# A change to a kernel

A Trainium2 kernel in Tile for eight cores. Each change is traced through the code before it is run; then its result is given, and at the end why.

## The inputs

From the reference program:

~~~python
kernel_name = 'mk_adaln_d1_jaxref_r4_70e246'
_drawn_inputs = setup_float32
def setup_float32(seed: int=0):
    np.random.seed(seed)
    _w = jnp.asarray
    def _L0_attn_setup():
        import jax, jax.numpy as jnp
        import numpy as np
        N_HEADS = 16
        D_MODEL = 256
        SEQ_LEN = 512
        BATCH = 4
        key = jax.random.key(0)
        k1, k2, k3 = jax.random.split(key, 3)
        std = 1.0 / np.sqrt(D_MODEL)
        x = jax.random.normal(k1, (BATCH, SEQ_LEN, D_MODEL), dtype=jnp.float32)
        w_qkv = std * jax.random.normal(k2, (D_MODEL, 3 * D_MODEL), dtype=jnp.float32)
        w_o = std * jax.random.normal(k3, (D_MODEL, D_MODEL), dtype=jnp.float32)
        return {'x': x, 'w_qkv': w_qkv, 'w_o': w_o}
    _L0_attn_in = _L0_attn_setup()
    def _L0_ffn_setup():
        import jax, jax.numpy as jnp
        import numpy as np
        N_EXPERTS = 8
        TOP_K = 2
        D_MODEL = 256
        HIDDEN = 1024
        ROUTED_H = 256
        BATCH, SEQ = (2, 1024)
        key = jax.random.key(0)
        ks = jax.random.split(key, 8)
        std = 0.02
        return {'x': jax.random.normal(ks[0], (BATCH, SEQ, D_MODEL), dtype=jnp.float32), 'w12': std * jax.random.normal(ks[1], (N_EXPERTS, 2 * ROUTED_H, D_MODEL), dtype=jnp.float32), 'w3': std * jax.random.normal(ks[2], (N_EXPERTS, D_MODEL, ROUTED_H), dtype=jnp.float32), 'shared_w1': std * jax.random.normal(ks[3], (HIDDEN, D_MODEL), dtype=jnp.float32), 'shared_w2': std * jax.random.normal(ks[4], (HIDDEN, D_MODEL), dtype=jnp.float32), 'shared_w3': std * jax.random.normal(ks[5], (D_MODEL, HIDDEN), dtype=jnp.float32), 'router_w': std * jax.random.normal(ks[6], (N_EXPERTS, D_MODEL), dtype=jnp.float32), 'expert_bias': jnp.zeros((N_EXPERTS,), dtype=jnp.float32)}
    _L0_ffn_in = _L0_ffn_setup()
    _L0_c = _w((lambda *s: np.random.randn(*s).astype(np.float32) * 0.05)(8, 256))
    _L0_wmod = _w((lambda *s: np.random.randn(*s).astype(np.float32) * 0.05)(256, 6 * 256) * 256 ** (-0.5))
    _d = {'L0_attn_x': _L0_attn_in['x'], 'L0_attn_w_qkv': _L0_attn_in['w_qkv'], 'L0_attn_w_o': _L0_attn_in['w_o'], 'L0_ffn_w12': _L0_ffn_in['w12'], 'L0_ffn_w3': _L0_ffn_in['w3'], 'L0_ffn_shared_w1': _L0_ffn_in['shared_w1'], 'L0_ffn_shared_w2': _L0_ffn_in['shared_w2'], 'L0_ffn_shared_w3': _L0_ffn_in['shared_w3'], 'L0_ffn_router_w': _L0_ffn_in['router_w'], 'L0_ffn_expert_bias': _L0_ffn_in['expert_bias'], 'L0_c': _L0_c, 'L0_wmod': _L0_wmod}
    _x0 = _d['L0_attn_x']
    _d['L0_attn_x'] = jax.random.normal(jax.random.fold_in(jax.random.key(0), 1), (8, 1024, 256), dtype=_x0.dtype)
    del _x0
    return _d
def setup_float32(seed=0):
    import zlib
    import numpy as np
    out = dict(_drawn_inputs(seed))
    spreads = {'L0_ffn_expert_bias': (0.0, 0.8)}
    factors = {'L0_ffn_w12': 8.0,
     'L0_ffn_w3': 8.0,
     'L0_ffn_shared_w1': 6.794,
     'L0_ffn_shared_w2': 6.728,
     'L0_ffn_shared_w3': 6.709,
     'L0_ffn_router_w': 8.0}
    for name, (base, spread) in spreads.items():
        noise = np.random.default_rng([zlib.crc32(name.encode()), seed]).standard_normal(out[name].shape)
        drawn = base * np.exp(spread * noise) if base else spread * noise
        out[name] = jnp.asarray(drawn.astype(out[name].dtype))
    for name, factor in factors.items():
        out[name] = (out[name] * factor).astype(out[name].dtype)
    return out
def setup_inputs():
    return {k: jnp.asarray(v).astype(jnp.bfloat16) for k, v in setup_float32(0).items()}
~~~

## The kernel

This version passes the check below.

~~~python
from concourse import mybir
import concourse.bass as bass
BF = mybir.dt.bfloat16
F32 = mybir.dt.float32
U32 = mybir.dt.uint32
ALU = mybir.AluOpType
AF = mybir.ActivationFunctionType
AX = mybir.AxisListType
CORES = ("core_a", "core_b", "hbm")
W = 2304
def input_shard_spec():
    return {
        "L0_attn_x": (CORES, None, None),
        "L0_c": (CORES, None),
        "L0_ffn_w12": (CORES, None, None),
        "L0_ffn_w3": (CORES, None, None),
        "L0_ffn_shared_w1": (CORES, None),
        "L0_ffn_shared_w2": (CORES, None),
        "L0_ffn_shared_w3": (None, CORES),
    }
def kernel(tc, ins, outs):
    nc = tc.nc
    out = outs[0]
    x_d = ins["L0_attn_x"]
    c_d = ins["L0_c"]
    wqkv_d, wo_d = ins["L0_attn_w_qkv"], ins["L0_attn_w_o"]
    w12_d, w3_d = ins["L0_ffn_w12"], ins["L0_ffn_w3"]
    s1_d, s2_d, s3_d = ins["L0_ffn_shared_w1"], ins["L0_ffn_shared_w2"], ins["L0_ffn_shared_w3"]
    rw_d, eb_d, wmod_d = ins["L0_ffn_router_w"], ins["L0_ffn_expert_bias"], ins["L0_wmod"]
    V, S, G, T = nc.vector, nc.scalar, nc.gpsimd, nc.tensor
    ALLC = [list(range(8))]
    with tc.sbuf_pool(name="const", bufs=1) as cp, tc.sbuf_pool(name="work", bufs=3) as wp, \
            tc.sbuf_pool(name="pt", bufs=5) as ptp, tc.sbuf_pool(name="hb", bufs=3) as hbp, \
            tc.tile_pool(name="dram", bufs=1, space=bass.MemoryType.DRAM) as dp, \
            tc.psum_pool(name="ps_sc", bufs=2) as ps_sc, tc.psum_pool(name="ps_o", bufs=1) as ps_o, \
            tc.psum_pool(name="ps_m", bufs=3) as ps_m, \
            tc.manual_schedule(engines={mybir.EngineType.PE, mybir.EngineType.Activation, mybir.EngineType.Pool, mybir.EngineType.DVE}):
        x_sb = cp.tile([128, 8, 256], BF, name="x_sb")
        xv = x_d[0, :, :].rearrange("(t p) d -> p t d", p=128)
        cT = cp.tile([128, 2], BF, name="cT")
        wmod = cp.tile([128, 2, 1536], BF, name="wmod")
        wmv = wmod_d[:, :].rearrange("(k p) n -> p k n", p=128)
        wqkv = cp.tile([128, 2, 16, 48], BF, name="wqkv")
        wn = cp.tile([128, 4, 256], BF, name="wn")
        wn3 = cp.tile([128, 2, 256], BF, name="wn3")
        ws1 = cp.tile([128, 256], BF, name="ws1")
        ws2 = cp.tile([128, 256], BF, name="ws2")
        ws3 = cp.tile([128, 2, 128], BF, name="ws3")
        rw = cp.tile([8, 256], BF, name="rw")
        eb = cp.tile([128, 8], BF, name="eb")
        wo = cp.tile([128, 2, 256], BF, name="wo")
        nc.sync.dma_start(out=x_sb[:, 0:2, :], in_=xv[:, 0:2, :])
        nc.scalar.dma_start(out=cT[:], in_=c_d[0, :].rearrange("(k p) -> p k", p=128))
        nc.sync.dma_start(out=x_sb[:, 2:8, :], in_=xv[:, 2:8, :])
        nc.scalar.dma_start(out=wmod[:, :, 0:512], in_=wmv[:, :, 0:512])
        nc.sync.dma_start(out=wqkv[:], in_=wqkv_d[:, :].rearrange("(k p) (h c) -> p k h c", p=128, h=16))
        nc.sync.dma_start(out=wn[:], in_=w12_d[0, :, :].rearrange("(a p) d -> p a d", p=128))
        nc.sync.dma_start(out=wn3[:], in_=w3_d[0, :, :].rearrange("(a p) d -> p a d", p=128))
        nc.sync.dma_start(out=ws1[:], in_=s1_d[:, :])
        nc.sync.dma_start(out=ws2[:], in_=s2_d[:, :])
        nc.sync.dma_start(out=ws3[:], in_=s3_d[:, :].rearrange("(a p) h -> p a h", p=128))
        nc.sync.dma_start(out=wmod[:, :, 512:1536], in_=wmv[:, :, 512:1536])
        nc.sync.dma_start(out=wo[:], in_=wo_d[:, :].rearrange("(k p) n -> p k n", p=128))
        nc.sync.dma_start(out=rw[:], in_=rw_d[:, :])
        nc.sync.dma_start(out=eb[:], in_=eb_d[:].partition_broadcast(128))
        warm = cp.tile([128, 512], BF, name="warm")
        V.memset(warm[:], 0.0)
        neghalf = cp.tile([128, 2], F32, name="neghalf")
        G.memset(neghalf[:], -0.5)
        ident = cp.tile([128, 128], BF, name="ident")
        G.affine_select(out=ident[:], in_=warm[:, 0:128], pattern=[[-1, 128]], base=0, channel_multiplier=1,
                        compare_op=ALU.not_equal, fill=1.0)
        tload = cp.tile([128, 1], F32, name="tload")
        S.activation(tload[:], warm[:, 0:1], AF.Exp)
        z = cp.tile([128, 8, 256], BF, name="z")
        hT = cp.tile([128, 2, 1024], BF, name="hT", tag="hT")
        wqp = cp.tile([128, 2, 16, 32], BF, name="wqp")
        wkp = cp.tile([128, 2, 16, 32], BF, name="wkp")
        VO = cp.tile([128, 8, 16, 17], BF, name="VO")
        QT = cp.tile([128, 4, 1024], BF, name="QT", tag="QT")
        KT = cp.tile([128, 4, 1024], BF, name="KT")
        AT = cp.tile([128, 2, 1024], BF, name="AT")
        x1 = cp.tile([128, 8, 256], F32, name="x1")
        h2T = cp.tile([128, 2, 1024], BF, name="h2T")
        modc = cp.tile([128, 8], F32, name="modc")
        gabs = cp.tile([128, 512], F32, name="gabs")
        gbc = cp.tile([128, 512], BF, name="gbc")
        wsh = cp.tile([128, W], BF, name="wsh")
        wall = cp.tile([128, 8, W], BF, name="wall")
        gB = [cp.tile([128, 8, 256], BF, name=f"gB{i}") for i in range(2)]
        g_d = dp.tile([4, 8, 256], BF, name="g_d")
        identf = cp.tile([128, 128], F32, name="identf")
        iota8 = cp.tile([128, 2, 8], F32, name="iota8")
        pwm = ps_m.tile([128, 512], F32, name="pwm", tag="m")
        for _ in range(18):
            T.matmul(pwm[:], warm[:, 0:128], warm[:], start=True, stop=True)
        sF = cp.tile([128, 2], F32, name="sF")
        S.activation(sF[:], cT[:], AF.Exp, scale=-1.0)
        for k in range(2):
            S.copy(wqp[:, k, :, 0:16], wqkv[:, k, :, 0:16])
            S.mul(wqp[:, k, :, 16:32], wqkv[:, k, :, 0:16], -1.0)
            S.copy(wkp[:, k, :, 0:16], wqkv[:, k, :, 16:32])
            S.mul(wkp[:, k, :, 16:32], wqkv[:, k, :, 16:32], -1.0)
        V.tensor_scalar_add(sF[:], sF[:], 1.0)
        V.reciprocal(sF[:], sF[:])
        V.tensor_tensor(out=sF[:], in0=sF[:], in1=cT[:], op=ALU.mult)
        sT = cp.tile([128, 2, 2], BF, name="sT")
        V.tensor_copy(sT[:, 0, :], sF[:])
        V.tensor_tensor(out=sT[:, 1, :], in0=sF[:], in1=sT[:, 0, :], op=ALU.subtract)
        def mod_cols(cols, base):
            pm = ps_m.tile([128, 512], F32, name="pm", tag="m")
            for i, col in enumerate(cols):
                for k in range(2):
                    T.matmul(pm[:, i:i + 1], wmod[:, k, col:col + 128], sT[:, 0, k:k + 1], start=(k == 0), stop=(k == 1))
            V.tensor_copy(modc[:, base:base + 2], pm[:, 0:2])
            V.tensor_scalar_add(modc[:, base + 2:base + 4], pm[:, 2:4], 1.0)
        def ln_stats(src, tp):
            mv = wp.tile([128, 2, 2], F32, name="mv", bufs=4)
            for u in range(2):
                st = wp.tile([128, 6], F32, name="st")
                V.bn_stats(out=st[:], in_=src[:, 2 * tp + u, :])
                V.bn_aggr(out=mv[:, u, :], in_=st[:])
            rs = wp.tile([128, 2], F32, name="rs", bufs=4)
            G.tensor_scalar(out=rs[:], in0=mv[:, :, 1], scalar1=1e-5, scalar2=None, op0=ALU.add)
            G.tensor_tensor(out=rs[:], in0=rs[:], in1=neghalf[:], op=ALU.pow)
            return mv, rs
        lns = {}
        def ln1(tp):
            mv, rs = lns[tp]
            for u in range(2):
                t = 2 * tp + u
                V.tensor_scalar(out=z[:, t, :], in0=x_sb[:, t, :], scalar1=mv[:, u, 0:1], scalar2=rs[:, u:u + 1],
                                op0=ALU.subtract, op1=ALU.mult)
        def proj(b, first):
            ts = slice(256 * b, 256 * b + 256)
            pt = ps_m.tile([128, 2, 256], BF, name="pt", tag="m")
            for u in range(2):
                for k in range(2):
                    T.transpose(pt[:, k, 128 * u:128 * u + 128], z[:, 2 * b + u, 128 * k:128 * k + 128], ident[:])
            for k in range(2):
                V.tensor_scalar(out=hT[:, k, ts], in0=pt[:, k, :], scalar1=modc[:, 2 + k:3 + k],
                                scalar2=modc[:, k:k + 1], op0=ALU.mult, op1=ALU.add)
            yield 330, 1000
            for g in range(4):
                pq = ps_m.tile([128, 2, 256], F32, name="pq", tag="m")
                for i, wsrc in enumerate((wqp, wkp)):
                    for k in range(2):
                        T.matmul(pq[:, i, :], wsrc[:, k, 4 * g:4 * g + 4, :].rearrange("p h c -> p (h c)"),
                                 hT[:, k, ts], start=(k == 0), stop=(k == 1))
                V.tensor_copy(QT[:, g, ts], pq[:, 0, :])
                if b < 2:
                    S.copy(KT[:, g, ts], pq[:, 1, :])
                else:
                    V.tensor_copy(KT[:, g, ts], pq[:, 1, :])
                yield 525, 0
                if g == 0:
                    pv = ps_m.tile([128, 2, 16, 16], F32, name="pv", tag="m")
                    for u in range(2):
                        t = 2 * b + u
                        for k in range(2):
                            T.matmul(pv[:, u], hT[:, k, 128 * t:128 * t + 128], wqkv[:, k, :, 32:48],
                                     start=(k == 0), stop=(k == 1))
                    V.tensor_copy(VO[:, 2 * b:2 * b + 2, :, 0:16].rearrange("p t h c -> p (t h) c"),
                                  pv[:].rearrange("p t h c -> p (t h) c"))
                    yield 525, 0
        lns[0] = ln_stats(x_sb, 0)
        lns[1] = ln_stats(x_sb, 1)
        mod_cols([0, 128, 256, 384], 0)
        ln1(0)
        pj = proj(0, True)
        next(pj)
        lns[2] = ln_stats(x_sb, 2)
        next(pj)
        G.memset(VO[:, :, :, 16:17], 1.0)
        ln1(1)
        next(pj)
        G.tensor_copy(identf[:], ident[:])
        for e in range(8):
            G.memset(iota8[:, :, e:e + 1], float(e))
        def weights():
            blocks = []
            for k in range(2):
                for a in range(4):
                    blocks.append((wn[:, a, 128 * k:128 * k + 128], 512 * k + 128 * a))
            for hc in range(2):
                for a in range(2):
                    blocks.append((wn3[:, a, 128 * hc:128 * hc + 128], 1024 + 256 * hc + 128 * a))
            for k in range(2):
                blocks.append((ws1[:, 128 * k:128 * k + 128], 1536 + 128 * k))
            for k in range(2):
                blocks.append((ws2[:, 128 * k:128 * k + 128], 1792 + 128 * k))
            for a in range(2):
                blocks.append((ws3[:, a, :], 2048 + 128 * a))
            for q in range(0, 18, 4):
                nb = min(4, 18 - q)
                pw = ps_m.tile([128, 512], BF, name="pwt", tag="m")
                for i in range(nb):
                    T.transpose(pw[:, 128 * i:128 * i + 128], blocks[q + i][0], ident[:])
                c0 = blocks[q][1]
                if q % 8:
                    V.tensor_copy(wsh[:, c0:c0 + 128 * nb], pw[:, 0:128 * nb])
                else:
                    S.copy(wsh[:, c0:c0 + 128 * nb], pw[:, 0:128 * nb])
                yield 330, 0
            with tc.collective(replica_groups=ALLC, shared_outs=[wall[:]], sems=1) as cc:
                cc.remote_dma_broadcast_einops(wall[:], wsh[:], remote_sem=cc.sems[0], repeat="R p f -> S p R f")
                cc.wait_inc(cc.sems[0], 16, acquire=[wall[:]])
        gb2 = cp.tile([128, 256], BF, name="gb2")
        rwT = cp.tile([128, 2, 8], BF, name="rwT")
        def gating():
            mod_cols([768, 896, 1024, 1152], 4)
            sB = cp.tile([128, 2, 2, 128], BF, name="sB")
            V.tensor_copy(sB[:].rearrange("p a k n -> p (a k) n"),
                          sT[:].rearrange("p a (k o) -> p (a k) o", o=1).to_broadcast([128, 4, 128]))
            yield 250, 600
            pg = ps_m.tile([128, 512], F32, name="pg", tag="m")
            for i, col in enumerate([512, 1280]):
                for q in range(4):
                    T.matmul(pg[:, 256 * i:256 * i + 256], sB[:, q // 2, q % 2, :], wmod[:, q % 2, col:col + 256],
                             start=(q == 0), stop=(q == 3))
            sg = cp.tile([128, 512], F32, name="sg")
            V.tensor_scalar(out=sg[:], in0=pg[:], scalar1=0.0, scalar2=2.0, op0=ALU.is_ge, op1=ALU.mult)
            S.activation(gabs[:], pg[:], AF.Abs)
            yield 1300, 0
            V.tensor_scalar_max(gabs[:], gabs[:], 0.25)
            V.scalar_tensor_tensor(out=gbc[:], in0=sg[:], scalar=-1.0, in1=gabs[:], op0=ALU.add, op1=ALU.mult)
            V.tensor_tensor(out=wo[:], in0=wo[:], in1=gbc[:, None, 0:256].to_broadcast([128, 2, 256]), op=ALU.mult)
            V.tensor_scalar_mul(gb2[:], gbc[:, 256:512], 0.5)
            yield 0, 0
            pr = ps_m.tile([128, 2, 8], BF, name="pr", tag="m")
            for k in range(2):
                T.transpose(pr[:, k, :], rw[:, 128 * k:128 * k + 128], ident[0:8, 0:8])
            V.tensor_copy(rwT[:], pr[:])
            yield 100, 0
        def fold():
            for r in range(8):
                G.tensor_tensor(out=wall[:, r, 2048:2304], in0=wall[:, r, 2048:2304], in1=gb2[:], op=ALU.mult)
                yield
            for r in range(8):
                for i in range(2):
                    c0 = 1024 + 256 * i
                    G.tensor_tensor(out=wall[:, r, c0:c0 + 256], in0=wall[:, r, c0:c0 + 256], in1=gb2[:], op=ALU.mult)
                    yield
        steps = [(b, g, ktp, jp) for b in range(4) for g in range(4) for ktp in range(b + 1) for jp in range(2)]
        tiles, po, ats = {}, {}, {}
        def qk(s):
            b, g, ktp, jp = s
            diag = ktp == b
            sc = ps_sc.tile([128, 2, 512], F32, name="sc", tag="sc")
            for kk in range(2):
                kt = 2 * ktp + kk
                q0 = 256 * b + (128 if diag and kk else 0)
                n = 256 * b + 256 - q0
                for jj in range(2):
                    j = 2 * jp + jj
                    T.matmul(sc[:, jj, 256 * kk:256 * kk + n], KT[32 * j:32 * j + 32, g, 128 * kt:128 * kt + 128],
                             QT[32 * j:32 * j + 32, g, q0:q0 + n], start=True, stop=True)
            ncol = 384 if diag else 512
            p = ptp.tile([128, 2, 512], BF, name="ptile", tag="pt")
            S.activation(p[:, :, 0:ncol], sc[:, :, 0:ncol], AF.Exp, scale=1.0 / 32.0)
            if diag:
                pd = p[:].rearrange("p j (a c) -> p j a c", c=256)[:, :, :, 0:128]
                G.affine_select(out=pd, in_=pd, pattern=[[0, 2], [0, 2], [1, 128]],
                                base=0, channel_multiplier=-1, compare_op=ALU.is_ge, fill=0.0)
            tiles[s] = p
        def pv(s):
            b, g, ktp, jp = s
            diag = ktp == b
            first = ktp == 0 and jp == 0
            if first:
                po[b, g] = ps_o.tile([128, 2, 4, 17], F32, name="po", tag="o")
                if g == 0:
                    ats[b] = wp.tile([128, 2, 256], BF, name="at")
            o, p = po[b, g], tiles.pop(s)
            for kk in range(2):
                kt = 2 * ktp + kk
                for jj in range(2):
                    j = 2 * jp + jj
                    for u in range(2):
                        if diag and kk and u == 0:
                            continue
                        c0 = 256 * kk + (128 * u if not (diag and kk) else 0)
                        T.matmul(o[:, u, j, :], p[:, jj, c0:c0 + 128], VO[:, kt, 4 * g + j, :],
                                 start=first, stop=(kt == 2 * b + u), skip_group_check=True)
                        first = False
            if ktp == b and jp == 1:
                at = ats[b]
                rc = wp.tile([128, 2, 4], F32, name="rc")
                V.reciprocal(rc[:], o[:, :, :, 16])
                V.tensor_tensor(out=at[:, :, 64 * g:64 * g + 64].rearrange("p u (j d) -> p u j d", j=4),
                                in0=o[:, :, :, 0:16],
                                in1=rc[:].rearrange("p u (j o) -> p u j o", o=1).to_broadcast([128, 2, 4, 16]),
                                op=ALU.mult)
        def post(b):
            at = ats[b]
            cs = slice(256 * b, 256 * b + 256)
            yield 0, 900
            pa = ps_m.tile([128, 2, 256], BF, name="pa", tag="m")
            for u in range(2):
                for k in range(2):
                    T.transpose(pa[:, k, 128 * u:128 * u + 128], at[:, u, 128 * k:128 * k + 128], ident[:])
            V.tensor_copy(AT[:, :, cs], pa[:])
            yield 330, 1000
            pw = ps_m.tile([128, 2, 256], F32, name="pw", tag="m")
            for u in range(2):
                t = 2 * b + u
                for k in range(2):
                    T.matmul(pw[:, u, :], AT[:, k, 128 * t:128 * t + 128], wo[:, k, :], start=(k == 0), stop=(k == 1))
            V.tensor_tensor(out=x1[:, 2 * b:2 * b + 2, :], in0=pw[:], in1=x_sb[:, 2 * b:2 * b + 2, :], op=ALU.add)
            mv, rs = ln_stats(x1, b)
            yield 650, 3300
            zf = wp.tile([128, 2, 256], F32, name="zf", bufs=2)
            for u in range(2):
                V.tensor_scalar(out=zf[:, u, :], in0=x1[:, 2 * b + u, :], scalar1=mv[:, u, 0:1], scalar2=rs[:, u:u + 1],
                                op0=ALU.subtract, op1=ALU.mult)
            yield 0, 700
            pt = ps_m.tile([128, 2, 256], F32, name="ptf", tag="m")
            for u in range(2):
                for k in range(2):
                    T.transpose(pt[:, k, 128 * u:128 * u + 128], zf[:, u, 128 * k:128 * k + 128], identf[:])
            h2f = wp.tile([128, 2, 256], F32, name="h2f", bufs=2)
            h2l = wp.tile([128, 2, 256], BF, name="h2l", bufs=2)
            for k in range(2):
                V.tensor_scalar(out=h2f[:, k, :], in0=pt[:, k, :], scalar1=modc[:, 6 + k:7 + k],
                                scalar2=modc[:, 4 + k:5 + k], op0=ALU.mult, op1=ALU.add)
            V.tensor_copy(h2T[:, :, cs], h2f[:])
            G.tensor_tensor(out=h2l[:], in0=h2f[:], in1=h2T[:, :, cs], op=ALU.subtract)
            bulk.append(ffn(b, 0))
            yield 660, 3000
            pl = ps_m.tile([128, 2, 8], F32, name="pl", tag="m")
            for u in range(2):
                for q in range(4):
                    src = h2T[:, q % 2, 256 * b + 128 * u:256 * b + 128 * u + 128] if q < 2 else h2l[:, q % 2, 128 * u:128 * u + 128]
                    T.matmul(pl[:, u, :], src, rwT[:, q % 2, :], start=(q == 0), stop=(q == 3))
            sc8 = wp.tile([128, 2, 8], F32, name="sc8")
            S.activation(sc8[:], pl[:], AF.Tanh, scale=0.5)
            yield 270, 600
            V.tensor_scalar(out=sc8[:], in0=sc8[:], scalar1=0.5, scalar2=0.5, op0=ALU.mult, op1=ALU.add)
            bi = wp.tile([128, 2, 8], F32, name="bi")
            V.tensor_tensor(out=bi[:], in0=sc8[:], in1=eb[:, None, :].to_broadcast([128, 2, 8]), op=ALU.add)
            mx = wp.tile([128, 2, 8], F32, name="mx")
            ix = wp.tile([128, 2, 8], U32, name="ix")
            for u in range(2):
                V.max_with_indices(out_max=mx[:, u, :], out_indices=ix[:, u, :], in_=bi[:, u, :])
            ixf = wp.tile([128, 2, 2], F32, name="ixf")
            V.tensor_copy(ixf[:], ix[:, :, 0:2])
            m0 = wp.tile([128, 2, 8], F32, name="m0")
            m1 = wp.tile([128, 2, 8], F32, name="m1")
            V.tensor_tensor(out=m0[:], in0=iota8[:], in1=ixf[:, :, 0:1].to_broadcast([128, 2, 8]), op=ALU.is_equal)
            V.tensor_tensor(out=m1[:], in0=iota8[:], in1=ixf[:, :, 1:2].to_broadcast([128, 2, 8]), op=ALU.is_equal)
            V.tensor_tensor(out=m0[:], in0=m0[:], in1=m1[:], op=ALU.add)
            ga = wp.tile([128, 2, 8], BF, name="ga")
            V.tensor_tensor(out=ga[:], in0=m0[:], in1=sc8[:], op=ALU.mult)
            yield 0, 2200
            pgt = ps_m.tile([8, 256], BF, name="pgt", tag="m")
            for u in range(2):
                T.transpose(pgt[:, 128 * u:128 * u + 128], ga[:, u, :], ident[:])
            gT = wp.tile([8, 256], BF, name="gT")
            V.tensor_copy(gT[:], pgt[:])
            if b < 3:
                nc.sync.dma_start(out=g_d[b, :, :], in_=gT[:])
                nc.sync.dma_start(out=gB[b % 2][:], in_=g_d[b, :, :].partition_broadcast(128))
                yield 100, 5000
            else:
                yield 100, 400
                for e in range(0, 8, 2):
                    pgb = ps_m.tile([128, 2, 256], F32, name="pgb", tag="m")
                    for i in range(2):
                        T.matmul(pgb[:, i, :], ident[0:8, e + i:e + i + 1].to_broadcast([8, 128]), gT[:], start=True, stop=True)
                    S.copy(gB[b % 2][:, e:e + 2, :], pgb[:])
                    yield 270, 0
            bulk.append(ffn(b, 1))
            bulk.append(ffn(b, 2))
        mine = cp.tile([128, 8, 256], BF, name="mine")
        every = cp.tile([128, 4, 8, 512], BF, name="every")
        xgs = {}
        def send(py, b, u0, u1):
            ts = slice(2 * b + u0, 2 * b + u1)
            cs = slice(256 * u0, 256 * u1)
            V.tensor_tensor(out=mine[:, ts, :], in0=py[:, u0:u1, :], in1=x1[:, ts, :], op=ALU.add)
            with tc.collective(replica_groups=ALLC, shared_outs=[every[:, b, :, cs]], sems=1) as cc:
                cc.remote_dma_broadcast_einops(every[:, b, :, cs], mine[:, ts, :].rearrange("p t d -> p (t d)"),
                                               remote_sem=cc.sems[0], repeat="R p f -> S p R f")
                cc.wait_inc(cc.sems[0], 16, acquire=[every[:, b, :, cs]])
            for r in range(8):
                nc.sync.dma_start(out=out[r, 256 * b + 128 * u0:256 * b + 128 * u1, :].rearrange("(t p) d -> p t d", p=128),
                                  in_=every[:, b, r, cs].rearrange("p (t d) -> p t d", t=u1 - u0))
        def ffn(b, kind):
            cs = slice(256 * b, 256 * b + 256)
            hh = hbp.tile([128, 8, 256], BF, name="hh8", bufs=2)
            def gated(r):
                xg = hbp.tile([128, 2, 256], BF, name="xg", bufs=4)
                G.tensor_tensor(out=xg[:], in0=h2T[:, :, cs], in1=gB[b % 2][:, None, r, :].to_broadcast([128, 2, 256]),
                                op=ALU.mult)
                xgs[b, r] = xg
            if kind == 1:
                gated(0)
                gated(1)
            def cols_of(n):
                if kind:
                    r, i = 4 * (kind - 1) + n // 2, n % 2
                    if i == 0 and r + 2 < 8:
                        gated(r + 2)
                    return r, [[512 * k + 256 * h + 128 * i for k in range(2)] for h in range(2)], xgs[b, r]
                return n, [[1536 + 256 * h + 128 * k for k in range(2)] for h in range(2)], h2T[:, :, cs]
            def first_layer(ph, n):
                r, cols, second = cols_of(n)
                for h in range(2):
                    for k in range(2):
                        T.matmul(ph[:, h, :], wall[:, r, cols[h][k]:cols[h][k] + 128], h2T[:, k, cs] if h == 0 else second[:, k, :],
                                 start=(k == 0), stop=(k == 1))
            n = 0
            while n < 8:
                if st["tail"] and n % 2 == 0:
                    ph = ps_sc.tile([128, 2, 2, 256], F32, name="ph2", tag="sc")
                    first_layer(ph[:, 0], n)
                    first_layer(ph[:, 1], n + 1)
                    sl = hbp.tile([128, 2, 256], BF, name="sl", bufs=2)
                    S.activation(sl[:], ph[:, :, 0, :], AF.Silu)
                    V.scalar_tensor_tensor(out=hh[:, n:n + 2, :], in0=sl[:], scalar=2.0, in1=ph[:, :, 1, :], op0=ALU.mult, op1=ALU.mult)
                    n += 2
                    yield 1050, 0
                    continue
                ph = ps_m.tile([128, 2, 256], F32, name="ph", tag="m")
                first_layer(ph, n)
                th = hbp.tile([128, 256], BF, name="th")
                S.activation(th[:], ph[:, 0, :], AF.Tanh, scale=0.5)
                uu = hbp.tile([128, 256], BF, name="uu")
                V.scalar_tensor_tensor(out=uu[:], in0=th[:], scalar=1.0, in1=ph[:, 0, :], op0=ALU.add, op1=ALU.mult)
                V.tensor_tensor(out=hh[:, n, :], in0=uu[:], in1=ph[:, 1, :], op=ALU.mult)
                n += 1
                yield 525, 0
            def out_part():
                py = ps_m.tile([128, 2, 256], F32, name="py", tag="m")
                for u in range(2):
                    if u and kind == 2 and b == 3:
                        py = ps_m.tile([128, 2, 256], F32, name="py", tag="m")
                    out_u(py, u)
                    yield 1050, 0
                ts = slice(2 * b, 2 * b + 2)
                if kind < 2:
                    V.tensor_tensor(out=x1[:, ts, :], in0=py[:], in1=x1[:, ts, :], op=ALU.add)
                elif b < 3:
                    send(py, b, 0, 2)
            def out_u(py, u):
                for n in range(8):
                    w = wall[:, n, 2048:2304]
                    if kind:
                        r, i = 4 * (kind - 1) + n // 2, n % 2
                        w = wall[:, r, 1024 + 256 * i:1280 + 256 * i]
                    T.matmul(py[:, u, :], hh[:, n, 128 * u:128 * u + 128], w, start=(n == 0), stop=(n == 7))
                if kind == 2 and b == 3:
                    send(py, b, u, u + 1)
            outq.append([2, out_part()])
        from collections import deque
        chain, bulk, poolq, outq = deque(), deque(), deque(), deque()
        st = dict(tail=False, now=0.0, acc=0.0, ready=0.0)
        def step_chain():
            try:
                cost, delay = next(chain[0])
            except StopIteration:
                chain.popleft()
                cost, delay = 0, 0
            st["now"] += cost
            st["acc"] -= cost
            st["ready"] = st["now"] + delay
        def step_bulk():
            q = bulk
            if outq and (outq[0][0] <= 0 or not bulk):
                q = outq
            try:
                cost, _ = next(q[0] if q is bulk else q[0][1])
                if q is bulk and outq:
                    outq[0][0] -= 1
            except StopIteration:
                q.popleft()
                cost = 0
            st["now"] += cost
            st["acc"] -= cost
        def fill(budget):
            st["acc"] += budget
            while st["acc"] > 0:
                if chain and st["ready"] <= st["now"]:
                    step_chain()
                elif bulk or outq:
                    step_bulk()
                else:
                    st["now"] += st["acc"]
                    st["acc"] = 0.0
        def finish(gen, q, step):
            while gen in q:
                step()
        wgen = weights()
        for _ in wgen:
            pass
        gens = {b: proj(b, False) for b in range(1, 4)}
        for _ in pj:
            pass
        def ln_rest():
            ln1(2)
            lns[3] = ln_stats(x_sb, 3)
            yield 0, 1300
            ln1(3)
        chain.append(gens[1])
        chain.append(gating())
        chain.append(ln_rest())
        n = len(steps)
        qk(steps[0])
        qk(steps[1])
        for i in range(n):
            b = steps[i][0]
            if i + 2 < n:
                b2 = steps[i + 2][0]
                if b2 != steps[i + 1][0]:
                    finish(gens[b2], chain, step_chain)
                qk(steps[i + 2])
            if i >= 1:
                pv(steps[i - 1])
                if steps[i][0] != steps[i - 1][0]:
                    pb = steps[i - 1][0]
                    if pb == 0:
                        poolq.append(fold())
                    chain.append(post(pb))
                    if pb + 2 < 4:
                        chain.append(gens[pb + 2])
            if poolq:
                try:
                    next(poolq[0])
                except StopIteration:
                    poolq.popleft()
            st["now"] += 600
            fill((1300, 1050, 850, 420)[b])
        pv(steps[n - 1])
        chain.append(post(3))
        st["tail"] = True
        while chain or bulk or outq:
            if chain and (st["ready"] <= st["now"] or not (bulk or outq)):
                step_chain()
            else:
                step_bulk()
~~~

## The check

Each version is built for the chip and then run in the instruction-level simulator with its race detector on. The run must end, and the outputs must be finite and agree with the reference within bounds. A version can fail by a data race, a semaphore race, a deadlock, NaN or inf, wrong values, a read of memory that it has not written, or a refusal by the build. The simulator fills memory that was never written with NaN and refuses most reads of bytes that still belong to an earlier tile. Tile gives a tile its slot at its first write; tiles of one tag take their slots in the order in which the code first writes them, while other ready work may be reordered; a deadlock over slots is found when the kernel is built. The race detector takes semaphore waits and drains, with what follows from them, as order. Queue order serves between TensorE's matmuls and transposes, except in the row-tile case below; on another engine it does not order a compute instruction's write after an earlier compute instruction's read, whatever the distance. It also counts as data races, when nothing orders them, two engines on one PSUM bank and 32-partition quadrant, reads included; two matmuls from different row tiles of one tiling mode into one bank and quadrant; and two Pool instructions in which different Q7 cores both read or both write the same 16 partitions, the cores being counted from each operand's start partition. A wait on an engine's compute instruction covers its earlier compute instructions. Most reads of SBUF or PSUM bytes last written under another tensor's name are refused, padding included.

## Change 1, to the kernel above

~~~diff
--- before.py
+++ after.py
@@ -125,6 +125,7 @@
             G.tensor_tensor(out=rs[:], in0=rs[:], in1=neghalf[:], op=ALU.pow)
             return mv, rs
         lns = {}
+        mqk = cp.tile([128, 2, 4, 4], F32, name="mqk")
         def ln1(tp):
             mv, rs = lns[tp]
             for u in range(2):
@@ -138,8 +139,11 @@
                 for k in range(2):
                     T.transpose(pt[:, k, 128 * u:128 * u + 128], z[:, 2 * b + u, 128 * k:128 * k + 128], ident[:])
             for k in range(2):
-                V.tensor_scalar(out=hT[:, k, ts], in0=pt[:, k, :], scalar1=modc[:, 2 + k:3 + k],
-                                scalar2=modc[:, k:k + 1], op0=ALU.mult, op1=ALU.add)
+                if first:
+                    V.tensor_scalar(out=hT[:, k, ts], in0=pt[:, k, :], scalar1=modc[:, 2 + k:3 + k],
+                                    scalar2=modc[:, k:k + 1], op0=ALU.mult, op1=ALU.add)
+                else:
+                    S.activation(hT[:, k, ts], pt[:, k, :], AF.Identity, scale=modc[:, 2 + k:3 + k], bias=modc[:, k:k + 1])
             yield 330, 1000
             for g in range(4):
                 pq = ps_m.tile([128, 2, 256], F32, name="pq", tag="m")
@@ -147,11 +151,9 @@
                     for k in range(2):
                         T.matmul(pq[:, i, :], wsrc[:, k, 4 * g:4 * g + 4, :].rearrange("p h c -> p (h c)"),
                                  hT[:, k, ts], start=(k == 0), stop=(k == 1))
-                V.tensor_copy(QT[:, g, ts], pq[:, 0, :])
-                if b < 2:
-                    S.copy(KT[:, g, ts], pq[:, 1, :])
-                else:
-                    V.tensor_copy(KT[:, g, ts], pq[:, 1, :])
+                for i, dst in enumerate((QT, KT)):
+                    V.tensor_scalar(out=dst[:, g, ts], in0=pq[:, i, :], scalar1=1.0, scalar2=None, op0=ALU.mult, op1=ALU.max,
+                                    accum_out=mqk[:, i, g, b:b + 1])
                 yield 525, 0
                 if g == 0:
                     pv = ps_m.tile([128, 2, 16, 16], F32, name="pv", tag="m")
@@ -160,8 +162,8 @@
                         for k in range(2):
                             T.matmul(pv[:, u], hT[:, k, 128 * t:128 * t + 128], wqkv[:, k, :, 32:48],
                                      start=(k == 0), stop=(k == 1))
-                    V.tensor_copy(VO[:, 2 * b:2 * b + 2, :, 0:16].rearrange("p t h c -> p (t h) c"),
-                                  pv[:].rearrange("p t h c -> p (t h) c"))
+                    S.copy(VO[:, 2 * b:2 * b + 2, :, 0:16].rearrange("p t h c -> p (t h) c"),
+                           pv[:].rearrange("p t h c -> p (t h) c"))
                     yield 525, 0
         lns[0] = ln_stats(x_sb, 0)
         lns[1] = ln_stats(x_sb, 1)
@@ -269,7 +271,7 @@
             first = ktp == 0 and jp == 0
             if first:
                 po[b, g] = ps_o.tile([128, 2, 4, 17], F32, name="po", tag="o")
-                if g == 0:
+                if g == 0 and b not in ats:
                     ats[b] = wp.tile([128, 2, 256], BF, name="at")
             o, p = po[b, g], tiles.pop(s)
             for kk in range(2):
@@ -502,35 +504,85 @@
             yield 0, 1300
             ln1(3)
         chain.append(gens[1])
+        chain.append(ln_rest())
+        chain.append(gens[2])
+        chain.append(gens[3])
+        def need_max():
+            mr = cp.tile([128, 8], F32, name="mr")
+            V.tensor_reduce(out=mr[:], in_=mqk[:].rearrange("p i g b -> p (i g) b"), axis=AX.X, op=ALU.max)
+            pm = ps_m.tile([128, 512], F32, name="pmx", tag="m")
+            pn = ps_m.tile([128, 512], F32, name="pnx", tag="m")
+            for i, p in enumerate((pm, pn)):
+                for g in range(4):
+                    T.matmul(p[0:1, 128 * g:128 * g + 128], mr[:, 4 * i + g:4 * i + g + 1], identf[:], start=True, stop=True)
+            hm = cp.tile([1, 2, 16], F32, name="hm")
+            for i, p in enumerate((pm, pn)):
+                V.tensor_reduce(out=hm[:, i, :], in_=p[0:1, :].rearrange("p (h c) -> p h c", c=32), axis=AX.X, op=ALU.max)
+            V.tensor_tensor(out=hm[:, 0, :], in0=hm[:, 0, :], in1=hm[:, 1, :], op=ALU.mult)
+            fl = cp.tile([1, 2], F32, name="fl")
+            V.tensor_reduce(out=fl[:, 0:1], in_=hm[:, 0, :], axis=AX.X, op=ALU.max)
+            fi = cp.tile([1, 1], mybir.dt.int32, name="fi")
+            V.tensor_scalar(out=fi[:], in0=fl[:, 0:1], scalar1=60.0, scalar2=None, op0=ALU.is_ge)
+            return nc.values_load(fi[0:1, 0:1], min_val=0, max_val=1)
+        def shift_by_max():
+            msk, mrow = x1[:, 0, 0:128], x1[:, 1, 0:128].rearrange("p (t h) -> p t h", h=16)
+            nm, mT, ones = AT[:, 0, 0:128].rearrange("p (t h) -> p t h", h=16), h2T[0:16, 0, :], h2T[0:1, 1, :]
+            G.memset(msk, 0.0)
+            G.affine_select(out=msk, in_=msk, pattern=[[-1, 128]], base=0, channel_multiplier=1, compare_op=ALU.is_ge, fill=-1e30)
+            G.memset(ones, 1.0)
+            for t in range(8):
+                nk = 128 * t + 128
+                for h in range(16):
+                    g, j = h // 4, h % 4
+                    sc = ps_sc.tile([128, 1024], F32, name="scm", tag="sc")
+                    for k0 in range(0, nk, 512):
+                        k1 = min(nk, k0 + 512)
+                        T.matmul(sc[:, k0:k1], QT[32 * j:32 * j + 32, g, 128 * t:128 * t + 128], KT[32 * j:32 * j + 32, g, k0:k1],
+                                 start=True, stop=True)
+                    V.tensor_tensor(out=sc[:, nk - 128:nk], in0=sc[:, nk - 128:nk], in1=msk, op=ALU.add)
+                    V.tensor_reduce(out=mrow[:, t, h:h + 1], in_=sc[:, 0:nk], axis=AX.X, op=ALU.max)
+            V.tensor_scalar_mul(nm, mrow, -1.0)
+            for t in range(8):
+                pmt = ps_m.tile([16, 128], BF, name="pmt", tag="m")
+                T.transpose(pmt[:], nm[:, t, :], ident[:])
+                V.tensor_copy(mT[:, 128 * t:128 * t + 128], pmt[:])
+            for j in range(4):
+                V.tensor_scalar_mul(QT[32 * j:32 * j + 1, :, :], QT[32 * j:32 * j + 1, :, :], 2.0)
+                for g in range(4):
+                    nc.sync.dma_start(out=QT[32 * j + 16:32 * j + 17, g, :], in_=mT[4 * g + j:4 * g + j + 1, :])
+                    nc.sync.dma_start(out=KT[32 * j + 16:32 * j + 17, g, :], in_=ones)
+            for s in steps[:8]:
+                qk(s)
+                pv(s)
+        def attend(lo, hi):
+            qk(steps[lo])
+            qk(steps[lo + 1])
+            for i in range(lo, hi):
+                b = steps[i][0]
+                if i + 2 < hi:
+                    qk(steps[i + 2])
+                if i > lo:
+                    pv(steps[i - 1])
+                    if b != steps[i - 1][0]:
+                        chain.append(post(b - 1))
+                if poolq:
+                    try:
+                        next(poolq[0])
+                    except StopIteration:
+                        poolq.popleft()
+                st["now"] += 600
+                fill((1300, 1050, 850, 420)[b])
+            pv(steps[hi - 1])
+        n = len(steps)
+        attend(0, 8)
+        finish(gens[3], chain, step_chain)
+        flag = need_max()
+        with tc.If(flag != 0, preferred_fallthrough_block=False):
+            shift_by_max()
         chain.append(gating())
-        chain.append(ln_rest())
-        n = len(steps)
-        qk(steps[0])
-        qk(steps[1])
-        for i in range(n):
-            b = steps[i][0]
-            if i + 2 < n:
-                b2 = steps[i + 2][0]
-                if b2 != steps[i + 1][0]:
-                    finish(gens[b2], chain, step_chain)
-                qk(steps[i + 2])
-            if i >= 1:
-                pv(steps[i - 1])
-                if steps[i][0] != steps[i - 1][0]:
-                    pb = steps[i - 1][0]
-                    if pb == 0:
-                        poolq.append(fold())
-                    chain.append(post(pb))
-                    if pb + 2 < 4:
-                        chain.append(gens[pb + 2])
-            if poolq:
-                try:
-                    next(poolq[0])
-                except StopIteration:
-                    poolq.popleft()
-            st["now"] += 600
-            fill((1300, 1050, 850, 420)[b])
-        pv(steps[n - 1])
+        poolq.append(fold())
+        chain.append(post(0))
+        attend(8, n)
         chain.append(post(3))
         st["tail"] = True
         while chain or bulk or outq:
~~~

### Trace

1. The hunks, in order.
 - `mqk`: a new const tile, [128, 2, 4, 4] F32, 128 bytes per partition.
 - `proj`: the hT evacuation moves to ScalarE for b ≥ 1.
 - `proj`: the QT and KT copies become `V.tensor_scalar` with `accum_out=mqk[:, i, g, b:b + 1]`.
 - `proj`: the VO copy moves from VectorE to ScalarE.
 - `pv`: `ats[b]` is created only when absent.
 - Driver: the chain becomes gens[1], ln_rest, gens[2], gens[3]. New are `need_max` (two "m" banks, a register load), `shift_by_max` inside `tc.If`, and `attend`. `gating`, `fold` and `post(0)` are queued after the If.

2. hT on ScalarE. `S.activation(hT[:, k, ts], pt[:, k, :], AF.Identity, scale=..., bias=...)` reads a bf16 PSUM tile and writes SBUF. The Trainium skill says that ScalarE reads any dtype from PSUM and takes [P, 1] scale and bias operands, computing func(scale·in + bias). That matches mult by modc[2+k] and add of modc[k]. modc[0:4] is written by `mod_cols([0, 128, 256, 384], 0)` before any of gens[1..3] starts. This one holds.

3. Is `accum_out` legal and complete? The input is an F32 PSUM slice, the output is bf16 SBUF, and the accumulator output is F32 [128, 1]. There is one PSUM tensor input, so the one-PSUM-input rule holds. With op0 = mult by 1.0 the copied values do not change. Columns written: i in 0..1, g in 0..3, b in 0..3, 32 in all. b = 0 comes from `for _ in pj` and the earlier `next(pj)` calls; b = 1..3 come from gens. `finish(gens[3], chain, step_chain)` runs the chain head by head until gens[3] has left it, and gens[1] and gens[2] stand in front. So all 32 columns are written before `mr` is reduced.

4. Does gens[2] or gens[3] read an unwritten z? `ln_rest` runs `ln1(2)`, sets `lns[3]`, then runs `ln1(3)`, and it is ahead of gens[2] in the deque. `lns[2]` was set after the first `next(pj)`. z tiles 4..7 are therefore written first.

5. `attend(0, 8)`. steps for b = 0: 4 g × 1 ktp × 2 jp = 8, so lo..hi is exactly block 0. First trip: qk(0), qk(1), qk(2), with no pv. Middle trip i = 4: qk(6), pv(3). Last trip i = 7: no qk, pv(6); then pv(7) after the loop. At most three p tiles are pending in five slots. These steps read QT, KT and VO for block 0, complete from `pj`. `poolq` is empty here, so no fold runs.

6. `need_max` slots. pm and pn take two of the three "m" slots. Every proj tile has had its last reader issued before its yield, and all proj generators are finished, so the slots come free. A matmul with an F32 stationary [128, 1] and moving identf [128, 128] writes one partition, 128 columns at 128·g; four of them fill one 2 KiB bank, no more. The reduction reads p[0:1, :], all 512 columns written. identf was written by `G.tensor_copy(identf[:], ident[:])` earlier. hm, fl and fi are each written before they are read.

7. What is the flag? h is near unit variance and w_qkv has standard deviation 1/16, so q and k entries are about N(0, 1). A head's largest magnitude over 16 × 1024 entries is near 4 to 5. The product is near 20 to 25, below 60. fi should be 0 and the branch skipped. Its body still has to build: DVE starts are 0, 32, 64, 96, and rows 32j+16 are reached by DMA only; "scm" is 4 KiB, the size of the existing "sc" slot; mrow, nm and mT are written whole before they are read. `pv` in the body finds `ats[0]` present, so `post(0)` keeps one tile. Nothing printed here fails. How the builder handles tiles first written in an If is not shown.

8. The order after the If. Lines: `chain.append(gating())`, `poolq.append(fold())`, `chain.append(post(0))`, `attend(8, n)`. Before, fold was queued only at the block 0 to 1 boundary, i = 8, after eight fills of 1300 had run the chain. With gens[1] costing 330 + 5·525 = 2955 and gating about 1650, gating was finished by then. Now gating is only appended just before. Question: does anything advance gating before fold's first instruction?

9. By hand, the call `attend(8, n)`: `qk(steps[8])`, `qk(steps[9])`. Trip i = 8: b = 1; `qk(steps[10])`; `if i > lo` is false. Then `if poolq: next(poolq[0])` runs fold's first segment. Only after that come `st["now"] += 600` and `fill(...)`. `qk` steps no generator, and `chain.append(gating())` only creates a generator object. So gating has executed zero lines at this point.

10. What fold's first segment reads: `G.tensor_tensor(out=wall[:, r, 2048:2304], in0=wall[:, r, 2048:2304], in1=gb2[:], op=ALU.mult)` with r = 0. wall is written by the broadcast in `weights()`. gb2 is `cp.tile([128, 256], BF, name="gb2")`, and its one writer is `V.tensor_scalar_mul(gb2[:], gbc[:, 256:512], 0.5)` in gating's third segment, after two yields. No memset or DMA touches gb2 elsewhere. The read is therefore issued in the program before the tile's first write.

11. Could the schedule turn this round? Pool and DVE are both in `tc.manual_schedule`, and dependencies follow the order of the code: the later write becomes a write after a read, and nothing makes fold wait for it. The first fill cannot help, since it comes after r = 0. At least one fold trip precedes the gb2 write, and likely several, because gating yields with a delay of 600 and then a cost of 1300. The tile has no write at its first read, so gb2 holds no defined bytes there.

12. The rest of gating's consumers. `post(0)` reads wo, modc[4:8] and rwT, but stands behind gating in the chain, so it is ordered. `post(b - 1)` is appended at each boundary, with the last by `chain.append(post(3))`. QT, KT and VO for b ≥ 1 are complete before `attend(8, n)`. New SBUF space is a few hundred bytes, and the PSUM pools are unchanged at 4 + 1 + 3 banks.

13. Weighing. The fault in steps 9 to 11 is certain on every schedule: fold multiplies wall by gb2 before gating has written gb2. If the simulator let NaN through, wall[:, 0, 2048:2304] would be poisoned, but the check refuses the unwritten read first. A refusal by the builder for a tile without a slot, or for the new If and register load, is the lesser alternative. The forecast is a read of never-written memory on gb2.

Verdict before the run: it reads memory that it has not written, or goes out of bounds (chance of passing: 6 in 100).

### Result

The version read memory that it had not written, or went out of bounds.

~~~text
concourse.bass_interp.WorkerFailure: Worker process crashed during simulation: 1 (exit code 1), 3 (exit code 1), 5 (exit code 1), 6 (exit code 1)
Worker 1 raised RuntimeError: Attempt to read data for sbuf tensor gb2_286 (id: 56) accessed memory that's uninitialized
(The other workers' errors are in this exception's `raised`, and on stderr.)
~~~

## Trying a fix

Steps 9 to 11 found it: `gb2_286` is the tile `gb2`, read by the first segment of `fold` in trip i = 8 before `gating` has run a line. A repair has to issue gating's write of `gb2` first; finishing `gating` before `attend(8, n)` does so and leaves fold's start in place.

~~~diff
--- before.py
+++ after.py
@@ -580,5 +580,7 @@
         with tc.If(flag != 0, preferred_fallthrough_block=False):
             shift_by_max()
-        chain.append(gating())
+        gate = gating()
+        chain.append(gate)
+        finish(gate, chain, step_chain)
         poolq.append(fold())
         chain.append(post(0))
~~~

`finish` issues all of gating, so `gb2`, `wo`, `rwT` and `modc[:, 4:8]` are written before their readers. Fold still takes 24 trips, i = 8 to 31. Counted by hand, the output of ffn(0, 0) starts near trip 19 and that of ffn(0, 2) near trip 34, behind the folds they need. The untested parts after the If, and values that depend on this emission order, remain the risk. Chance of passing: 83 in 100.

The patched version passed the check.

The pass confirms the cause, though the patched version was not run on a chip. The patch cures the fault: the read of `gb2` now follows its write in the code. It gives up spreading gating's segments among block 1's attention steps. The forecast's trips 19 and 34 are wrong: with the budget that `finish` overdraws, and the delays, counted in, the output of ffn(0, 0) starts near i = 22 and that of ffn(0, 2) near i = 43. Both are still behind the folds they need, which end at i = 15 and i = 31; the run prints neither number. That every fold multiply precedes its FFN reader still rests on the driver's pacing, with no explicit guard.

## Why change 1 failed

The rule is that dependencies follow the order in which the code emits instructions: a read emitted before its tile's first write never waits for that write. Before the change gating was on the chain from the start, and fold was queued only at i = 8, after eight fills had driven the chain.

A chip would be harmed too (not run): by the code, at least `wall[:, 0, 2048:2304]` would be multiplied by whatever bytes lie in `gb2`.

The trace in hindsight. The forecast was right, and steps 9 to 11 decided it. Step 8's cost for gens[1] recounts: 330 and five yields of 525 give 2955; gating's 250 + 1300 + 0 + 100 gives 1650. Eight fills of 1300 are 10400; part of that is discarded while the chain waits out its delays, but the third segment of gating, which writes `gb2`, still runs by i = 5 in the earlier kernel. Step 11's "likely several" trips rested on a guess about pacing; the first trip suffices. Step 7's flag value is printed by no run, but the patched version keeps the same If and `need_max` and passed, which settles the doubt whether the builder accepts them. Step 5's "At most three p tiles are pending" is false: at i = 1 `qk(steps[3])` comes before `pv(steps[0])`, so four are pending at the peak, which five slots still hold.

To carry over. When generators that emit instructions are re-queued, step the driver by hand from its first trip and check that each tile's write is emitted before the segment that reads the tile.
